# A change to a kernel

A Trainium2 kernel in raw Bass. Each change is traced through the code before it is run; then its result is given, and at the end why.

## The inputs

From the reference program:

~~~python
kernel_name = 'mk_decoder_preln_d1_seqx_r8_83f4bb'
~~~

The reference program's inputs, by name, type and shape:

~~~text
x: float32 [64, 64, 128]
ctx_768: float32 [64, 64, 96]
L0_attn_key: float32 [4, 256, 128]
L0_attn_value: float32 [4, 256, 128]
L0_attn_in_proj_weight: float32 [384, 128]
L0_attn_out_proj_weight: float32 [128, 128]
L0_xattn_Wq: float32 [128, 128]
L0_xattn_bq: float32 [128]
L0_xattn_Wk: float32 [96, 128]
L0_xattn_bk: float32 [128]
L0_xattn_Wv: float32 [96, 128]
L0_xattn_bv: float32 [128]
L0_xattn_W1: float32 [128, 256]
L0_xattn_b1: float32 [256]
L0_xattn_W2: float32 [256, 128]
L0_xattn_b2: float32 [128]
L0_ffn_wq: float32 [128, 128]
L0_ffn_wk: float32 [128, 128]
L0_ffn_wv: float32 [128, 128]
L0_ffn_wo: float32 [128, 128]
L0_ffn_w_router: float32 [128, 8]
L0_ffn_wg: float32 [8, 128, 384]
L0_ffn_wu: float32 [8, 128, 384]
L0_ffn_wd: float32 [8, 384, 128]
L0_ffn_g1: float32 [128]
L0_ffn_g2: float32 [128]
~~~

## The kernel

This version passes the check below. Parts that the changes do not touch are left out, as marked.

~~~python
from contextlib import ExitStack
import numpy as np
import concourse.bass as bass
from concourse import mybir
F32 = mybir.dt.float32
BF16 = mybir.dt.bfloat16
I32 = mybir.dt.int32
ALU = mybir.AluOpType
ACT = mybir.ActivationFunctionType
AX = mybir.AxisListType
P = 128
BATCH, SEQ, E, CE = 64, 64, 128, 96
HEADS, D = 16, 8
TOKENS = BATCH * SEQ
TILE, SUB = 512, 4
TILES = TOKENS // TILE
SUBS = TOKENS // P
EXPERTS, HIDDEN = 8, 384
HC = HIDDEN // P
FF = 256
W_GATE, W_UP, W_DOWN = 0, HIDDEN, 2 * HIDDEN
W_ALL = W_DOWN + HC * E
USED = (2 * TOKENS + EXPERTS * (P - 1)) // P
BLOCKS = USED + 1
UNROLL = 8
DUMMIES = USED - 2 * TOKENS // P
REGION = TOKENS // P + 1
ROW = E + 2
HELD = 4
SCALE = float(D) ** -0.5
VW = HEADS * (D + 1)
HALF = HEADS // 2
SLOTS = 4
GROUPS = HEADS // SLOTS
ROWS = P // GROUPS
QUARTER = P // 4
BANKS = 4
C_ID, C_ROT, C_LOW, C_COS, C_SIN, C_MASK, C_IOTA, C_BLK = 0, 128, 256, 384, 448, 512, 576, 584
C_ROW = C_BLK + BLOCKS
C_PAD = C_ROW + 2 * SUBS
C_ALL = C_PAD + EXPERTS + DUMMIES
N_FIRST_LOADS, N_LOADS = 3, 18
MOVED = 2 * SUB * 16
def slot_row(c):
    h, d = divmod(c, D)
    return h // SLOTS * ROWS + d * SLOTS + h % SLOTS
def by_slot(w):
    return w.rearrange("p (g k d) -> p g d k", g=GROUPS, d=D)
def in_slots(w):
    return w.rearrange("p (g d k) -> p g d k", g=GROUPS, d=D)
def constants():
# ... lines 52 to 64 left out
    c[:, C_COS:C_COS + SEQ] = np.tile(np.repeat(np.cos(emb).T, SLOTS, axis=0), (GROUPS, 1))
    c[:, C_SIN:C_SIN + SEQ] = np.tile(np.repeat(np.sin(emb).T, SLOTS, axis=0), (GROUPS, 1))
# ... lines 67 to 75 left out
SELF, CROSS, ROTARY = range(3)
KINDS = 3
JOBS = sorted(((t, k) for t in range(TILES) for k in range(KINDS)), key=lambda x: 3 * x[0] + 10 * x[1])
N_JOBS = len(JOBS)
TILE_OF, KIND_OF = [t for t, _ in JOBS], [k for _, k in JOBS]
JOB_OF = {x: n for n, x in enumerate(JOBS)}
DISTANCE = 4
assert all(JOB_OF[t, k + 1] - JOB_OF[t, k] >= DISTANCE for t in range(TILES) for k in range(KINDS - 1))
STEPS = {
    2: {SELF: (((), ("st",)), ((), ("ap",)), ((), ("xT",)), (("k",), ())),
        CROSS: (((), ("st",)), ((), ("ap", "cT")), ((), ("k",)), ((), ("xT",))),
        ROTARY: (((), ("st",)), ((), ("ap",)), ((), ("xT",)), (("k",), ("kr", "ap3")))},
    1: {SELF: ((("q",), ("v",)), ((), ()), ((), ()), ((), ())),
        CROSS: ((("q",), ("v",)), ((), ()), ((), ()), ((), ())),
        ROTARY: ((("q",), ("qr",)), ((), ("v",)), ((), ()), ((), ()))},
    -1: {SELF: (((), ()), (("oT",), ("wo",)), ((), ()), ((), ())),
         CROSS: (((), ()), (("oT",), ("h0",)), (("h1",), ()), (("ff",), ())),
         ROTARY: (((), ()), (("oT",), ("wo", "st2")), ((), ("ap2",)), ((), ("hT",)))},
    -2: {SELF: (((), ()), ((), ()), ((), ()), ((), ())),
         CROSS: (((), ()), ((), ()), ((), ()), ((), ())),
         ROTARY: (((), ("lg",)), ((), ("rk",)), ((), ("s0",)), ((), ("s1",)))},
    -3: {SELF: (((), ()), ((), ()), ((), ()), ((), ())),
         CROSS: (((), ()), ((), ()), ((), ()), ((), ())),
         ROTARY: (((), ()), ((), ("s2", "s3")), ((), ()), ((), ()))},
}
MOVES = ("s0", "s1", "s2", "s3")
NOT_ON_PE = ("st", "ap", "ap3", "st2", "ap2") + MOVES
def steps_at(n, p, place):
    for away in (-3, -2, -1, 1, 2):
        if 0 <= n + away < N_JOBS:
            for name in STEPS[away][KIND_OF[n + away]][p][place]:
                yield name, n + away
def first_steps():
    for name in ("st", "ap", "xT", "k", "q", "v"):
        yield name, 0
    for name in ("st", "ap", "xT", "k"):
        yield name, 1
def last_steps():
    last = N_JOBS - 1
    yield "lg", last - 1
    yield "s2", last - 2
    yield "s3", last - 2
    yield "oT", last
    yield "wo", last
    yield "rk", last - 1
    yield "st2", last
    yield "ap2", last
    for name in MOVES:
        yield name, last - 1
    for name in ("hT", "lg", "rk") + MOVES:
        yield name, last
def walk(steps, scores, shift, attend, exps):
    for n in range(N_JOBS):
        for p in range(SUB):
            following = (n, p + 1) if p < SUB - 1 else (n + 1, 0)
            if following[0] < N_JOBS:
                scores(*following)
                shift(*following)
            steps(steps_at(n, p, 0))
            if p > 0:
                attend(n, p - 1)
            elif n > 0:
                attend(n - 1, SUB - 1)
            exps(n, p)
            steps(steps_at(n, p, 1))
    attend(N_JOBS - 1, SUB - 1)
    steps(last_steps())
class Use:
    def __init__(self, c):
        self.c, self.bank = c, c % BANKS
    def filled(self):
        return self.c + 1
    def drained(self):
        return self.c // BANKS + 1
def count_uses():
    uses, norms = {}, {}
    def new(key):
        uses[key] = Use(len(uses))
    def steps(items):
        for name, n in items:
            if name in ("st", "st2"):
                norms[name, n] = len(norms) + 1
            if name not in NOT_ON_PE:
                new((name, n))
    def exps(n, p):
        for g in range(2):
            new(("tr", n, p, g))
# ... lines 163 to 165 left out
USES, NORMS = count_uses()
THIRDS = {m: 0 for m in range(-1, len(NORMS) + 1)}
# ... lines 168 to 170 left out
N_USES = len(USES)
def wait(eng, sem, value):
    if value > 0:
        eng.wait_ge(sem, value)
def build(nc, a, out):
    with ExitStack() as ctx:
        _build(nc, ctx, a, out)
def _build(nc, ctx, a, out):
    def sb(name, shape, dt=F32):
        return ctx.enter_context(nc.sbuf_tensor(name, shape, dt))
    def sem(name):
        return ctx.enter_context(nc.semaphore(name))
    const = sb("const", [P, C_ALL])
# ... lines 184 to 217 left out
    h1T = sb("h1T", [P, 2, TILE])
    hT = sb("hT", [P, TILE])
    qT = [sb(f"qT{r}", [P, TILE]) for r in range(2)]
    kS = [sb(f"kS{r}", [P, TILE]) for r in range(2)]
    room = [sb(f"room{r}", [P, HEADS * TILE]) for r in range(2)]
    xs = [room[0][:, HALF * TILE + t * TILE:HALF * TILE + (t + 1) * TILE].rearrange("p (s e) -> p s e", s=SUB)
          for t in range(TILES)]
    rope = room[1][:, HALF * TILE:(HALF + 4) * TILE].rearrange("p (k t) -> p k t", k=4)
    kbd = [room[r][:, 0:SLOTS * TILE].rearrange("p (h t) -> p h t", h=SLOTS) for r in range(2)]
    vbd = [sb(f"vbd{r}", [P, 2 * SUB * VW]) for r in range(2)]
    shifted = [sb(f"shifted{r}", [P, HEADS, SEQ]) for r in range(2)]
    probsT = [sb(f"probsT{r}", [P, HEADS // 2, P]) for r in range(2)]
    rmax = [sb(f"rmax{r}", [P, HEADS]) for r in range(2)]
    rden = [sb(f"rden{r}", [P, HEADS]) for r in range(2)]
    att = [sb(f"att{r}", [P, SUB, E]) for r in range(2)]
    ones = sb("ones", [P, P])
    warm = sb("warm", [P, 1])
    logits = sb("logits", [P, SUB, EXPERTS])
    top = sb("top", [P, 2, SUB])
    first_at = sb("first_at", [P, 2, SUB])
    less, keyed, second = [sb(name, [P, SUB, EXPERTS]) for name in ("less", "keyed", "second")]
    chosen = sb("chosen", [P, 2, SUB, EXPERTS])
    sel = sb("sel", [P, SUB, EXPERTS])
    carried = sb("carried", [P, SUB + 1, EXPERTS])
    at_expert = sb("at_expert", [P, 2, SUB, EXPERTS])
    pos_f = sb("pos_f", [P, 2, SUB])
    pos_i = [sb(f"pos_i{r}", [P, 2, SUB], I32) for r in range(2)]
    gap, w1st, wsum = [sb(name, [P, SUB]) for name in ("gap", "w1st", "wsum")]
    region_at = sb("region_at", [P, EXPERTS])
    last_row = sb("last_row", [P, EXPERTS])
    pad_at = sb("pad_at", [1, EXPERTS], I32)
    counts_i = sb("counts_i", [1, EXPERTS], I32)
    blocks_i = sb("blocks_i", [1, EXPERTS], I32)
    blocks_f = sb("blocks_f", [1, 4, EXPERTS])
    expert_at = sb("expert_at", [1, BLOCKS], I32)
    base_at = sb("base_at", [1, BLOCKS], I32)
    past = sb("past", [1, 2, BLOCKS, EXPERTS])
    past_sum = sb("past_sum", [1, 3, BLOCKS])
    pads = room[0][:, SLOTS * TILE:SLOTS * TILE + (EXPERTS + DUMMIES) * ROW].rearrange("p (k c) -> p k c", c=ROW)
    spare = room[1][:]
    def spare_pair(at, n):
        return [spare[:, at + r * n:at + (r + 1) * n] for r in range(2)]
    xb = [spare[:, r * ROW:(r + 1) * ROW] for r in range(UNROLL)]
    yb_at = UNROLL * ROW
    yb = [spare[:, yb_at + r * P:yb_at + (r + 1) * P] for r in range(UNROLL)]
    xbT_at = yb_at + UNROLL * P
    xbT = spare_pair(xbT_at, P)
    th, hh = [spare_pair(xbT_at + 2 * P + 2 * k * HIDDEN, HIDDEN) for k in range(2)]
# ... lines 266 to 269 left out
    moved_dram = nc.dram_tensor("moved_dram", [(EXPERTS * REGION + DUMMIES) * P, ROW], F32).ap()
    y_dram = nc.dram_tensor("y_dram", [2 * TOKENS + (EXPERTS + DUMMIES) * P, E], F32).ap()
    banks = ctx.enter_context(nc.psum_tensor("ps_s", [P, GROUPS, 512], F32))
    ps_s = banks[:, :, 0:SLOTS * SEQ].rearrange("p g (k s) -> p g k s", k=SLOTS)
    ring = [ctx.enter_context(nc.psum_tensor(f"ring{r}", [P, 512], F32)) for r in range(BANKS)]
# ... lines 275 to 293 left out
    ring_filled = sem("ring_filled")
    ring_drained = [sem(f"ring_drained{r}") for r in range(BANKS)]
# ... lines 296 to 306 left out
    sel_ready = sem("sel_ready")
    gap_ready = sem("gap_ready")
    weight_ready = sem("weight_ready")
    doubled = sem("doubled")
    rows_known = sem("rows_known")
# ... lines 312 to 314 left out
    pads_known = sem("pads_known")
# ... lines 316 to 319 left out
    y_stored = [sem(f"y_stored{r}") for r in range(UNROLL)]
    xbT_filled, xbT_copied = sem("xbT_filled"), sem("xbT_copied")
    gu_filled, tanh_ready, gated, h_ready = sem("gu_filled"), sem("tanh_ready"), sem("gated"), sem("h_ready")
    w_copied = sem("w_copied")
    y_filled, y_copied = sem("y_filled"), sem("y_copied")
    PARTS = 8
    y_loaded = [sem(f"y_loaded{t}") for t in range(PARTS)]
    first_added = sem("first_added")
    summed = sem("summed")
    stored = sem("stored")
    def used(*key):
        return USES[key]
    chain = [0]
    def in_turn(dve, ins):
        chain[0] += 1
        ins.then_inc(dve_chain, 1)
        dve.wait_ge(dve_chain, chain[0])
    def choose_dve(dve, n):
        V, t, u = nc.vector, TILE_OF[n], used("lg", n)
        iota = const[:, C_IOTA:C_IOTA + EXPERTS].unsqueeze(1).broadcast_to([P, SUB, EXPERTS])
        def wide(x):
            return x.unsqueeze(2).broadcast_to([P, SUB, EXPERTS])
        dve.wait_ge(ring_filled, u.filled())
        V.tensor_copy(logits[:], ring[u.bank][:, 0:SUB * EXPERTS].rearrange("p (s e) -> p s e", s=SUB))\
         .then_inc(ring_drained[u.bank], 1)
        dve.wait_ge(ring_drained[u.bank], u.drained())
        for k, src in enumerate((logits, second)):
            in_turn(dve, V.reduce_max(top[:, k, :], src[:], AX.X))
            in_turn(dve, V.tensor_tensor(less[:], src[:], wide(top[:, k, :]), ALU.is_lt))
            in_turn(dve, V.scalar_tensor_tensor(keyed[:], less[:], float(EXPERTS), iota, ALU.mult, ALU.add))
            in_turn(dve, V.tensor_reduce(first_at[:, k, :], keyed[:], AX.X, ALU.min))
            in_turn(dve, V.tensor_tensor(chosen[:, k], iota, wide(first_at[:, k, :]), ALU.is_equal))
            if k == 0:
                in_turn(dve, V.scalar_tensor_tensor(second[:], chosen[:, 0], -1e30, logits[:], ALU.mult, ALU.add))
        wait(dve, weight_ready, t)
        V.tensor_tensor(gap[:], top[:, 1, :], top[:, 0, :], ALU.subtract).then_inc(gap_ready, 1)
        V.tensor_copy(carried[:, 0, :], region_at[:] if t == 0 else carried[:, SUB, :])
        in_turn(dve, V.tensor_tensor(sel[:], chosen[:, 0], chosen[:, 1], ALU.add))
        for s in range(SUB):
            add = V.tensor_tensor(carried[:, s + 1, :], carried[:, s, :], sel[:, s, :], ALU.add)
            if s < SUB - 1:
                in_turn(dve, add)
            else:
                add.then_inc(sel_ready, 1)
    def place_dve(dve, n):
        V, t, u = nc.vector, TILE_OF[n], used("rk", n)
        dve.wait_ge(ring_filled, u.filled())
        rank = ring[u.bank][:, 0:SUB * EXPERTS].rearrange("p (s e) -> p s e", s=SUB)
        if t == TILES - 1:
            in_turn(dve, V.tensor_copy(last_row[:], ring[u.bank][:, SUB * EXPERTS:(SUB + 1) * EXPERTS]))
        V.tensor_tensor(at_expert[:], chosen[:], rank.unsqueeze(1).broadcast_to([P, 2, SUB, EXPERTS]), ALU.mult)\
         .then_inc(ring_drained[u.bank], 1)
        dve.wait_ge(ring_drained[u.bank], u.drained())
        in_turn(dve, V.reduce_sum(pos_f[:], at_expert[:], AX.X))
        r = t % 2
        wait(dve, rows_moved[r], MOVED * (t // 2))
        V.tensor_copy(pos_i[r][:], pos_f[:])
        rows = const[:, C_ROW:C_ROW + 2 * SUBS].rearrange("p (k s) -> p k s", k=2)[:, :, t * SUB:(t + 1) * SUB]
        V.tensor_copy(moved[r][:].bitcast(I32)[:, :, :, E], rows)
        dve.wait_ge(weight_ready, t + 1)
        in_turn(dve, V.tensor_scalar(wsum[:], w1st[:], 2.0, 2.0, ALU.mult, ALU.add))
        in_turn(dve, V.reciprocal(moved[r][:, 0, :, E + 1], wsum[:]))
        V.tensor_tensor(moved[r][:, 1, :, E + 1], w1st[:], moved[r][:, 0, :, E + 1], ALU.mult).then_inc(rows_known, 1)
    def tables_dve(dve):
        V = nc.vector
        V.tensor_copy(pad_at[:], last_row[0:1, :]).then_inc(pads_known, 1)
        in_turn(dve, V.tensor_scalar(counts_i[:], last_row[0:1, :], float(P - 1), None, ALU.add))
        in_turn(dve, V.tensor_scalar(blocks_i[:], counts_i[:], 7, None, ALU.logical_shift_right))
        in_turn(dve, V.tensor_copy(blocks_f[:, 3, :], blocks_i[:]))
        first = const[0:1, C_IOTA:C_IOTA + EXPERTS]
        in_turn(dve, V.scalar_tensor_tensor(blocks_f[:, 3, :], first, -float(REGION), blocks_f[:, 3, :],
                                            ALU.mult, ALU.add))
        a0, b0 = 3, 0
        for k in (1, 2, 4):
            V.tensor_copy(blocks_f[:, b0, 0:k], blocks_f[:, a0, 0:k])
            in_turn(dve, V.tensor_tensor(blocks_f[:, b0, k:], blocks_f[:, a0, k:], blocks_f[:, a0, 0:EXPERTS - k],
                                         ALU.add))
            a0, b0 = b0, 1 - b0
        ends = blocks_f[:, a0, :]
        in_turn(dve, V.tensor_scalar(blocks_f[:, 2, :], blocks_f[:, 3, :], -1.0, float(REGION), ALU.mult, ALU.add))
        block = const[0:1, C_BLK:C_BLK + BLOCKS]
        def wide(x):
            return x.unsqueeze(1).broadcast_to([1, BLOCKS, EXPERTS])
        in_turn(dve, V.tensor_tensor(past[:, 0], block.unsqueeze(2).broadcast_to([1, BLOCKS, EXPERTS]), wide(ends),
                                     ALU.is_ge))
        V.reduce_sum(past_sum[:, 0], past[:, 0], AX.X)
        in_turn(dve, V.tensor_tensor(past[:, 1], past[:, 0], wide(blocks_f[:, 2, :]), ALU.mult))
        in_turn(dve, V.reduce_sum(past_sum[:, 1], past[:, 1], AX.X))
        V.tensor_scalar(expert_at[:], past_sum[:, 0], float(EXPERTS - 1), float(W_ALL), ALU.min, ALU.mult)
        in_turn(dve, V.tensor_tensor(past_sum[:, 2], past_sum[:, 1], block, ALU.add))
        V.tensor_scalar(base_at[:], past_sum[:, 2], float(P), None, ALU.mult).then_inc(experts_known, 1)
    def blocks(step):
        for j in range(USED):
            step(*divmod(j, UNROLL))
    def later(eng, sem_, value):
        if value > 0:
            eng.wait_ge(sem_, value)
    def there(i, c):
        return 0 <= i * UNROLL + c < USED
# ... lines 419 to 422 left out
    def experts_sp(sp):
        sp.wait_ge(pads_known, 1)
        for e in range(EXPERTS):
            at = sp.value_load(pad_at[0:1, e:e + 1], min_val=0, max_val=(EXPERTS * REGION - 1) * P)
            sp.dma_start(moved_dram[bass.ds(at, P), :], pads[:, e, :]).then_inc(pads_stored, 16)
        sp.wait_ge(experts_known, 1)
        for r in range(2):
            sp.wait_ge(rows_moved[r], MOVED * TILES // 2)
        sp.wait_ge(pads_stored, 16 * (EXPERTS + DUMMIES))
        for j in range(USED):
# ... lines 433 to 444 left out
        for t in range(TILES):
            sp.wait_ge(summed, t + 1)
            sp.dma_start(out_t[t], residual[:, t * SUB:(t + 1) * SUB, :]).then_inc(stored, 16)
        sp.wait_ge(stored, 16 * TILES)
    def experts_pool(pool):
        G = nc.gpsimd
        for j in range(USED):
            r = j % UNROLL
            pool.wait_ge(y_copied, j + 1)
            G.indirect_dma_start(out=y_dram, in_=yb[r], in_offset=None,
                                 out_offset=bass.IndirectOffsetOnAxis(ap=xb[r].bitcast(I32)[:, E:E + 1], axis=0))\
             .then_inc(y_stored[r], 16)
    def experts_pe(pe):
# ... lines 458 to 460 left out
        def expert(i, c):
            j = i * UNROLL + c
            at = expert_at[0:1, j:j + 1]
            return pe.value_load(at, min_val=0, max_val=(EXPERTS - 1) * W_ALL)
        def weights(at, column, n):
            span = (EXPERTS - 1) * W_ALL + n
            return w_exp[:].rearrange("p x c -> p (x c)")[:, column:column + span][:, bass.ds(at, n)]
        def rows_T(i, c):
            r = c % UNROLL
            pe.wait_ge(xb_loaded[r], (i + c // UNROLL) * 16 + 16)
            later(pe, xbT_copied, i * UNROLL + c)
            nc.tensor.transpose(x_bank, xb[r][:, 0:E], ident).then_inc(xbT_filled, 1)
        def gate_up(i, c):
            j, r = i * UNROLL + c, c % 2
            pe.wait_ge(xbT_copied, j + 1)
            pe.wait_ge(w_copied, j + 1)
            later(pe, h_ready, j - 1)
            for bank, column in ((g_bank, W_GATE), (u_bank, W_UP)):
                for k in range(HC):
                    w = w_held[c % HELD][:, column + k * P:column + (k + 1) * P]
                    last = mm(bank[r][:, k * P:(k + 1) * P], w, xbT[r], start=True, stop=True)
            last.then_inc(gu_filled, 1)
        def down(i, c, e):
            j, r = i * UNROLL + c, c % 2
            pe.wait_ge(h_ready, j + 1)
            later(pe, y_copied, j - 1)
            for k in range(HC):
                last = mm(y_bank[r], hh[r][:, k * P:(k + 1) * P], weights(e, W_DOWN + k * E, E),
                          start=(k == 0), stop=(k == HC - 1))
            last.then_inc(y_filled, 1)
# ... lines 491 to 495 left out
        def step(i, c):
            e = expert(i, c)
            if there(i, c + 3):
                rows_T(i, c + 3)
            if there(i, c + 2):
                gate_up(i, c + 2)
            down(i, c, e)
        blocks(step)
    def experts_act(act):
        def hold_weights(i, c):
            j = i * UNROLL + c
            at = expert_at[0:1, j:j + 1]
            e = act.value_load(at, min_val=0, max_val=(EXPERTS - 1) * W_ALL)
            span = (EXPERTS - 1) * W_ALL + W_DOWN
            w = w_exp[:].rearrange("p x c -> p (x c)")[:, 0:span][:, bass.ds(e, W_DOWN)]
            later(act, gu_filled, j - HELD + 1)
            nc.scalar.activation(w_held[c % HELD], w, ACT.Copy).then_inc(w_copied, 1)
        def rows_out(i, c):
            j = i * UNROLL + c
            act.wait_ge(xbT_filled, j + 1)
            later(act, gu_filled, j - 1)
            nc.scalar.activation(xbT[c % 2], x_bank, ACT.Copy).then_inc(xbT_copied, 1)
        def tanh(i, c):
            j, r = i * UNROLL + c, c % 2
            act.wait_ge(gu_filled, j + 1)
            later(act, h_ready, j - 1)
            nc.scalar.activation(th[r], g_bank[r], ACT.Tanh, scale=0.5).then_inc(tanh_ready, 1)
        act.wait_ge(experts_known, 1)
        act.wait_ge(gate_up_ready, 1)
        for c in range(3):
            hold_weights(0, c)
# ... lines 527 to 531 left out
        def step(i, c):
            if there(i, c + 3):
                rows_out(i, c + 3)
                hold_weights(i, c + 3)
            if there(i, c + 2):
                tanh(i, c + 2)
        blocks(step)
    def experts_dve(dve):
        V = nc.vector
        def gate(i, c):
            j, r = i * UNROLL + c, c % 2
            dve.wait_ge(tanh_ready, j + 1)
            V.scalar_tensor_tensor(th[r], th[r], 1.0, g_bank[r], ALU.add, ALU.mult).then_inc(gated, 1)
            later(dve, y_filled, j - 1)
            dve.wait_ge(gated, j + 1)
            V.tensor_tensor(hh[r], th[r], u_bank[r], ALU.mult).then_inc(h_ready, 1)
        def copy_y(i, c):
            r = c % UNROLL
            dve.wait_ge(y_filled, i * UNROLL + c + 1)
            later(dve, y_stored[r], (i + c // UNROLL) * 16)
            V.tensor_scalar(yb[r], y_bank[c % 2], xb[r][:, E + 1:E + 2], None, ALU.mult).then_inc(y_copied, 1)
        gate(0, 0)
        gate(0, 1)
        def step(i, c):
            if there(i, c + 2):
                gate(i, c + 2)
            copy_y(i, c)
        blocks(step)
    def combine_dve(dve):
        V = nc.vector
        dve.wait_ge(base_ready, TILES)
        y0, y1 = y_both
        for t in range(TILES):
            sl = slice(t * SUB, (t + 1) * SUB)
            dve.wait_ge(y_loaded[t], 32)
            V.tensor_tensor(y0[:, sl, :], y0[:, sl, :], residual[:, sl, :], ALU.add).then_inc(first_added, 1)
            dve.wait_ge(first_added, t + 1)
            V.tensor_tensor(residual[:, sl, :], y0[:, sl, :], y1[:, sl, :], ALU.add).then_inc(summed, 1)
    block = ctx.enter_context(nc.Block())
    x_t = a["x"].rearrange("b q e -> (b q) e").rearrange("(t s p) e -> t p s e", s=SUB, p=P)
    c_t = a["ctx_768"].rearrange("b q e -> (b q) e").rearrange("(t s p) e -> t p s e", s=SUB, p=P)
    out_t = out.rearrange("b q e -> (b q) e").rearrange("(t s p) e -> t p s e", s=SUB, p=P)
    def column(name, lo=0):
        return a[name][lo:lo + P].rearrange("(p o) -> p o", o=1)
    def nothing(n, p):
        pass
    @block.sync
    def _(sp):
        def load_x(t):
            sp.dma_start(xs[t], x_t[t]).then_inc(x_loaded[t], 16)
        def load_ctx(t):
            if t >= 2:
                sp.wait_ge(ring_filled, used("cT", JOB_OF[t - 2, CROSS]).filled())
            sp.dma_start(cin[t % 2][:], c_t[t]).then_inc(ctx_loaded[t % 2], 16)
        first = [(w_given[:, 0:3, :], a["L0_attn_in_proj_weight"].rearrange("(k p) e -> p k e", p=P)),
# ... lines 587 to 589 left out
        for dst, src in first:
            sp.dma_start(dst, src).then_inc(first_loaded, 16)
        load_x(1)
        loads = [(w_given_f[:, 0, :], a["L0_ffn_wq"]), (w_given_f[:, 1, :], a["L0_ffn_wk"]),
# ... lines 594 to 604 left out
        for dst, src in loads:
            sp.dma_start(dst, src).then_inc(weights_loaded, 16)
        def spread_keys(n):
            r = n % 2
# ... lines 609 to 612 left out
            if KIND_OF[n] == ROTARY:
                sp.wait_ge(k_rotated, TILE_OF[n] + 1)
            else:
                u = used("k", n)
                sp.wait_ge(ring_drained[u.bank], u.drained())
            for k in range(SLOTS):
                sp.dma_start(kbd[r][k:P:SLOTS, k, :], kS[r][k:P:SLOTS, :]).then_inc(kbd_loaded[r], 16)
        def store_dummies():
            sp.wait_ge(pads_ready, 1)
            for k in range(DUMMIES):
                rows = (EXPERTS * REGION + k) * P
                sp.dma_start(moved_dram[rows:rows + P, :], pads[:, EXPERTS + k, :]).then_inc(pads_stored, 16)
        def load_experts():
            sp.dma_start(w_exp[:, :, W_GATE:W_UP], a["L0_ffn_wg"].rearrange("x p h -> p x h"))\
              .then_inc(experts_loaded, 16)
            sp.dma_start(w_exp[:, :, W_UP:W_DOWN], a["L0_ffn_wu"].rearrange("x p h -> p x h"))\
              .then_inc(experts_loaded, 16)
            for k in range(HC):
                sp.dma_start(w_exp[:, :, W_DOWN + k * E:W_DOWN + (k + 1) * E],
                             a["L0_ffn_wd"][:, k * P:(k + 1) * P, :].rearrange("x p e -> p x e"))\
                  .then_inc(experts_loaded, 16)
# ... lines 634 to 651 left out
    def _(pe):
        mm = nc.tensor.matmul
        setup = banks[:, 2, :].rearrange("p (k c) -> p k c", c=P)
        def setup_first():
            pe.wait_ge(first_loaded, 16 * N_FIRST_LOADS)
            for k in range(4):
                last = nc.tensor.transpose(setup[:, k, :], w_given[:, k, :], ident)
            last.then_inc(setup_filled, 1)
            pe.wait_ge(setup_drained, 1)
        def setup_rotated():
# ... lines 662 to 672 left out
            pe.wait_ge(setup_drained, 3)
        def transposes(ps_g, src, rows=P):
            for s in range(SUB):
                last = nc.tensor.transpose(ps_g[0:rows, s * P:(s + 1) * P], src[:, s, :], ident)
            return last
        def values(ps_g, src, w):
            halves = w.rearrange("p (k q d) -> p q k d", q=2, d=D)
            for b in range(2 * SUB):
                for q in range(2):
                    o = ps_g[SEQ * q:SEQ * q + SEQ, b * SEQ:(b + 1) * SEQ].rearrange("p (k d) -> p k d", d=D)
                    last = mm(o, src[:, b * SEQ:(b + 1) * SEQ], halves[:, q], start=True, stop=True)
            return last
        def drained(u):
            pe.wait_ge(ring_drained[u.bank], u.drained())
        def free(u):
            wait(pe, ring_drained[u.bank], u.drained() - 1)
        def use(name, n):
            if name in NOT_ON_PE:
# ... lines 691 to 694 left out
            if name == "xT":
                pe.wait_ge(normed, NORMS["st", n])
            elif name == "hT":
                pe.wait_ge(normed, NORMS["st2", n])
            elif name == "cT":
                pe.wait_ge(ctx_loaded[t % 2], 16 * (t // 2 + 1))
# ... lines 701 to 709 left out
            elif name == "rk":
                pe.wait_ge(sel_ready, t + 1)
                pe.wait_ge(pool_const, 2)
            else:
# ... lines 714 to 749 left out
            else:
# ... lines 751 to 753 left out
                last = mm(ps_g[:], w, (cT if kind == CROSS and name == "k" else xT)[:], start=True, stop=True)
            last.then_inc(ring_filled, 1)
        def scores(n, p):
            pair, r = n * SUB + p, n % 2
            causal = KIND_OF[n] != CROSS
            wait(pe, centered, pair)
            if causal:
                for j in range(GROUPS // 2):
# ... lines 762 to 766 left out
            if p == 0:
                pe.wait_ge(kbd_loaded[r], 16 * SLOTS * (n // 2 + 1))
                if KIND_OF[n] == ROTARY:
                    pe.wait_ge(q_rotated, TILE_OF[n] + 1)
                else:
                    drained(used("q", n))
# ... lines 773 to 779 left out
        def transpose_scores(n, p):
            pe.wait_ge(centered, n * SUB + p + 1)
            flat = shifted[p % 2][:].rearrange("p h k -> p (h k)")
            for g in range(2):
                u = used("tr", n, p, g)
                free(u)
                for k in range(4):
                    c = (4 * g + k) * P
                    last = nc.tensor.transpose(ring[u.bank][:, k * P:(k + 1) * P], flat[:, c:c + P], ident)
                last.then_inc(ring_filled, 1)
        def attend(n, p):
            r, u = n % 2, used("att", n, p)
# ... lines 792 to 796 left out
            for k in range(HEADS // 2):
                c = 2 * (D + 1) * k
                for quarter in range(4):
                    rows = slice(QUARTER * quarter, QUARTER * quarter + QUARTER)
                    at = (2 * p + quarter // 2) * VW + c
                    last = mm(ring[u.bank][rows, c:c + 2 * (D + 1)], probsT[p % 2][:, k, rows],
                              vbd[r][:, at:at + 2 * (D + 1)], start=True, stop=True)
            last.then_inc(ring_filled, 1)
        def steps(items):
            for name, n in items:
                use(name, n)
# ... lines 808 to 813 left out
        for r in range(BANKS):
            pe.wait_ge(ring_drained[r], (N_USES - r + BANKS - 1) // BANKS)
        experts_pe(pe)
    @block.scalar
    def _(act):
        def exps(n, p):
            pair = n * SUB + p
            if pair >= 2:
                act.wait_ge(ring_filled, used("att", *divmod(pair - 2, SUB)).filled())
            for g in range(2):
                u = used("tr", n, p, g)
                act.wait_ge(ring_filled, u.filled())
                nc.scalar.activation(probsT[p % 2][:, 4 * g:4 * g + 4, :],
                                     ring[u.bank][:].rearrange("p (k c) -> p k c", c=P), ACT.Exp, scale=SCALE)\
                  .then_inc(ring_drained[u.bank], 1)
        def apply(n):
            m, t, kind = NORMS["st", n], TILE_OF[n], KIND_OF[n]
            act.wait_ge(factors_ready, m)
            r = m % 2
            for s in range(SUB):
                bias = shift[r][:, 1 if kind == ROTARY else 0, s:s + 1]
                scale = (rboth if kind == ROTARY else rstd)[r][:, s:s + 1]
                last = nc.scalar.activation(xh[:, s, :], xs[t][:, s, :], ACT.Identity, bias=bias, scale=scale)
            last.then_inc(normed, 1)
        def apply_third(n):
            m, t = NORMS["st", n], TILE_OF[n]
            r = m % 2
            for s in range(SUB):
                last = nc.scalar.activation(fres[t % 4][:, s, :], xs[t][:, s, :], ACT.Identity,
                                            bias=shift[r][:, 0, s:s + 1], scale=rstd[r][:, s:s + 1])
            last.then_inc(third_rows, 1)
        def apply_rms(n):
            m, t = NORMS["st2", n], TILE_OF[n]
            act.wait_ge(factors_ready, m)
            wait(act, rows_moved[t % 2], MOVED * (t // 2))
            for s in range(SUB):
                last = nc.scalar.activation(hn[t % 2][:, s, :], hres[:, s, :], ACT.Copy, scale=rstd[m % 2][:, s:s + 1])
            last.then_inc(normed, 1)
        def values_out(u, n):
            act.wait_ge(ring_filled, u.filled())
            v = vbd[n % 2][:].rearrange("p (k c) -> p k c", c=2 * (D + 1))
            ps = ring[u.bank][:].rearrange("p (k c) -> p k c", c=D)
            for q in range(2):
                rows = slice(SEQ * q, SEQ * q + SEQ)
                last = nc.scalar.activation(v[rows, :, q * (D + 1):q * (D + 1) + D], ps[rows], ACT.Copy)
            last.then_inc(ring_drained[u.bank], 1)
        def use(name, n):
            kind, r = KIND_OF[n], n % 2
            if name == "ap":
                apply(n)
            elif name == "ap2":
                apply_rms(n)
            elif name == "ap3":
                apply_third(n)
            elif name == "rk":
                act.wait_ge(gap_ready, TILE_OF[n] + 1)
                nc.scalar.activation(w1st[:], gap[:], ACT.Exp).then_inc(weight_ready, 1)
            if name in MOVES or name in ("st", "ap", "ap3", "st2", "ap2", "wo", "ff", "lg", "rk", "qr", "kr") or (kind == ROTARY and name in ("q", "k")):
                return
            u = used(name, n)
            if name == "v":
                values_out(u, n)
                return
            if name == "k":
                wait(act, kbd_loaded[r], 16 * SLOTS * (n // 2))
            act.wait_ge(ring_filled, u.filled())
            ps_g = ring[u.bank]
            if name == "xT":
                ins = nc.scalar.activation(xT[:], ps_g[:], ACT.Copy)
            elif name == "cT":
                ins = nc.scalar.activation(cT[:], ps_g[0:CE, :], ACT.Copy)
            elif name == "oT" and kind == CROSS:
                ins = nc.scalar.activation(oT[:], ps_g[:], ACT.Identity, bias=cols[:, 2:3])
            elif name == "oT":
                ins = nc.scalar.activation(oT[:], ps_g[:], ACT.Copy)
            elif name == "hT":
# ... lines 890 to 896 left out
            elif name == "k":
                ins = (nc.scalar.activation(kS[r][:], ps_g[:], ACT.Identity, bias=bias_qk[:, 1:2]) if kind == CROSS
                       else nc.scalar.activation(kS[r][:], ps_g[:], ACT.Copy))
            ins.then_inc(ring_drained[u.bank], 1)
        def steps(items):
            for name, n in items:
                use(name, n)
        act.wait_ge(small_ready, 1)
        nc.scalar.activation(warm[:], small[:, 0:1], ACT.Exp)
        act.wait_ge(x_loaded[0], 16)
        first = first_steps()
        for name, n in first:
            use(name, n)
            if name == "ap":
                break
        act.wait_ge(setup_filled, 1)
        given = banks[:, 2, :].rearrange("p (k c) -> p k c", c=P)
        for k in range(2):
            nc.scalar.activation(in_slots(w_a[:, k, :]), by_slot(given[:, k, :]), ACT.Copy)
        nc.scalar.activation(w_a[:, 2:4, :], given[:, 2:4, :], ACT.Copy).then_inc(setup_drained, 1)
        act.wait_ge(pool_const, 1)
        steps(first)
        act.wait_ge(weights_loaded, 16 * N_LOADS)
        turned = banks[:, 2, 0:2 * P].rearrange("p (k c) -> p k c", c=P)
        act.wait_ge(setup_filled, 2)
        nc.scalar.activation(bias_qk[:], banks[:, 2, 2 * P:2 * P + 2], ACT.Copy)
        nc.scalar.activation(w_turned[:], turned, ACT.Copy).then_inc(setup_drained, 1)
        act.wait_ge(setup_filled, 3)
        nc.scalar.activation(w_f[:, 3:5, :], turned, ACT.Copy).then_inc(setup_drained, 1)
        walk(steps, nothing, nothing, nothing, exps)
        act.wait_ge(experts_loaded, 16 * (2 + HC))
        nc.scalar.activation(w_exp[:, :, 0:W_DOWN], w_exp[:, :, 0:W_DOWN], ACT.Copy, scale=cols[:, 6:7])\
          .then_inc(gate_up_ready, 1)
        experts_act(act)
    @block.vector
    def _(dve):
        V = nc.vector
        def shift_scores(n, p):
            pair = n * SUB + p
            dve.wait_ge(scores_ready, pair + 1)
            V.reduce_max(rmax[p % 2][:].rearrange("p (g k) -> p g k", g=GROUPS), ps_s, AX.X).then_inc(rmax_ready, 1)
            if pair >= 2:
                dve.wait_ge(ring_filled, used("tr", *divmod(pair - 2, SUB), 1).filled())
            dve.wait_ge(rmax_ready, pair + 1)
            V.tensor_tensor(shifted[p % 2][:].rearrange("p (g k) s -> p g k s", g=GROUPS), ps_s,
                            rmax[p % 2][:].rearrange("p (g k) -> p g k", g=GROUPS).unsqueeze(3)
                            .broadcast_to([P, GROUPS, SLOTS, SEQ]), ALU.subtract)\
             .then_inc(centered, 1)
        def normalise(n, p):
            r, u = n % 2, used("att", n, p)
            dve.wait_ge(ring_filled, u.filled())
            o = ring[u.bank][:, 0:VW].rearrange("p (h c) -> p h c", h=HEADS)
            V.reciprocal(rden[p % 2][:], o[:, :, D]).then_inc(rden_ready, 1)
            dve.wait_ge(rden_ready, n * SUB + p + 1)
            V.tensor_tensor(att[r][:, p, :].rearrange("p (h d) -> p h d", h=HEADS), o[:, :, 0:D],
                            rden[p % 2][:].unsqueeze(2).broadcast_to([P, HEADS, D]), ALU.mult)\
             .then_inc(ring_drained[u.bank], 1)
        def stats_of(m, src):
            wait(dve, mv_ready, m - 1)
            for s in range(SUB):
                last = V.bn_stats(stats[:, s, :], src[:, s, :])
            last.then_inc(stats_ready, 1)
            wait(dve, factors_ready, m - 2)
            dve.wait_ge(stats_ready, m)
            for s in range(SUB):
                last = V.bn_aggr(mv[m % 2][:, s, :], stats[:, s, :])
            last.then_inc(mv_ready, 1)
        def table(c):
            return const[:, c:c + SEQ].unsqueeze(1).broadcast_to([P, 2 * SUB, SEQ])
        def by_seq(ap):
            return ap.rearrange("p (b q) -> p b q", q=SEQ)
        def use(name, n):
            kind, t = KIND_OF[n], TILE_OF[n]
            if name == "st":
                if kind == SELF:
                    dve.wait_ge(x_loaded[t], 16)
                else:
                    u = used("wo" if kind == CROSS else "ff", JOB_OF[t, kind - 1])
                    dve.wait_ge(ring_drained[u.bank], u.drained())
                stats_of(NORMS["st", n], xs[t])
            elif name == "st2":
                u = used("wo", n)
                dve.wait_ge(ring_drained[u.bank], u.drained())
                stats_of(NORMS["st2", n], hres)
            elif name == "lg":
                choose_dve(dve, n)
            elif name == "rk":
                place_dve(dve, n)
            elif name in ("wo", "ff", "qr", "kr") or (kind == ROTARY and name in ("q", "k")):
                u = used(name, n)
                if name == "ff":
                    dve.wait_ge(b2_added, t + 1)
                elif name == "wo" and kind == ROTARY:
                    wait(dve, base_ready, t)
                    dve.wait_ge(third_rows, t + 1)
                elif name in ("q", "qr"):
                    wait(dve, q_rotated, t)
                elif name in ("k", "kr"):
                    wait(dve, k_rotated, t)
                dve.wait_ge(ring_filled, u.filled())
                ps_g = ring[u.bank]
                drained = ring_drained[u.bank]
                by_sub = ps_g[:].rearrange("p (s e) -> p s e", s=SUB)
                if name == "ff" or name == "wo" and kind == SELF:
                    V.tensor_tensor(xs[t], by_sub, xs[t], ALU.add).then_inc(drained, 1)
                elif name == "wo":
                    V.tensor_tensor(hres[:], by_sub, fres[t % 4][:], ALU.add).then_inc(drained, 1)
                else:
                    k = ("q", "qr", "k", "kr").index(name)
                    V.tensor_tensor(by_seq(rope[:, k, :]), by_seq(ps_g[:]), table(C_SIN if k % 2 else C_COS), ALU.mult)\
                     .then_inc(drained, 1)
        def steps(items):
            for name, n in items:
                use(name, n)
# ... lines 1011 to 1018 left out
        V.tensor_copy(identb[:], ident)
        V.tensor_copy(maskb[:], const[:, C_MASK:C_MASK + SEQ]).then_inc(casts_ready, 1)
        V.tensor_scalar(region_at[:], const[:, C_IOTA:C_IOTA + EXPERTS], float(REGION), None, ALU.mult)
        steps(first)
# ... lines 1023 to 1028 left out
        V.tensor_scalar(w_f[:, 2, :], w_f[:, 2, :], cols[:, 5:6], None, ALU.mult)
        V.tensor_scalar(w_r[:], w_r[:], cols[:, 6:7], None, ALU.mult).then_inc(const_ready, 1)
        shift_scores(0, 0)
        dve.wait_ge(pads_zero, 1)
        V.tensor_copy(pads.bitcast(I32)[:, :, E], const[:, C_PAD:C_PAD + EXPERTS + DUMMIES]).then_inc(pads_ready, 1)
        walk(steps, nothing, shift_scores, normalise, nothing)
        tables_dve(dve)
# ... lines 1036 to 1038 left out
    def _(pool):
        G = nc.gpsimd
# ... lines 1041 to 1046 left out
        count = [0]
        def step(out_, x, y, op, last=None):
            wait(pool, pool_step, count[0])
            ins = G.tensor_tensor(out_, x, y, op)
            ins.then_inc(pool_step, 1)
            count[0] = count[0] + 1
            if last is not None:
                pool.wait_ge(pool_step, count[0])
                pool.sem_inc(last, 1)
        def layer_norm(m, both):
            r = m % 2
            var, mean = mv[r][:, :, 1], mv[r][:, :, 0]
            pool.wait_ge(mv_ready, m)
            wait(pool, normed, m - 2)
            wait(pool, third_rows, THIRDS[m - 2])
            step(pt[:, 0, :], var, eps5, ALU.add)
            step(rstd[r][:], pt[:, 0, :], neg_half, ALU.pow)
# ... lines 1064 to 1073 left out
        def rms(m):
            r = m % 2
            var, mean = mv[r][:, :, 1], mv[r][:, :, 0]
            pool.wait_ge(mv_ready, m)
            wait(pool, normed, m - 2)
            wait(pool, third_rows, THIRDS[m - 2])
            step(pt[:, 0, :], mean, mean, ALU.mult)
            step(pt[:, 1, :], pt[:, 0, :], var, ALU.add)
            step(pt[:, 2, :], pt[:, 1, :], eps6, ALU.add)
            step(rstd[r][:], pt[:, 2, :], neg_half, ALU.pow, factors_ready)
        def use(name, n):
# ... lines 1085 to 1089 left out
            elif name == "ap" and kind == CROSS:
                pool.wait_ge(normed, NORMS["st", n])
                G.tensor_tensor(xs[t], xs[t], b2[:].unsqueeze(1).broadcast_to([P, SUB, E]),
                                ALU.add).then_inc(b2_added, 1)
            elif name == "ap2":
                G.tensor_tensor(xs[t], hres[:], xs[t], ALU.add).then_inc(base_ready, 1)
                pool.wait_ge(normed, NORMS["st2", n])
                wait(pool, rows_moved[t % 2], MOVED * (t // 2))
                G.tensor_copy(moved[t % 2][:, 1, :, 0:E], hn[t % 2]).then_inc(doubled, 1)
            elif name in MOVES:
                s = MOVES.index(name)
                pool.wait_ge(rows_known, t + 1)
                pool.wait_ge(doubled, t + 1)
                for k in range(2):
# ... lines 1104 to 1106 left out
            elif name in ("qr", "kr"):
                u = used(name, n)
                pool.wait_ge(ring_drained[u.bank], u.drained())
                if name == "kr":
                    wait(pool, kbd_loaded[r], 16 * SLOTS * (n // 2))
                    G.tensor_tensor(kS[r][:], rope[:, 2, :], rope[:, 3, :], ALU.add).then_inc(k_rotated, 1)
                else:
                    G.tensor_tensor(qT[r][:], rope[:, 0, :], rope[:, 1, :], ALU.add).then_inc(q_rotated, 1)
        def steps(items):
            for name, n in items:
                use(name, n)
# ... lines 1118 to 1140 left out
INPUTS = ["x", "ctx_768", "L0_attn_in_proj_weight", "L0_attn_out_proj_weight",
# ... lines 1142 to 1145 left out
def kernel(**inputs):
# ... lines 1147 to 1153 left out
    args = {n[3:]: nc.dram_tensor(n, v.shape, _mybir.dt.from_np(v.dtype), kind="ExternalInput").ap()
            for n, v in arrays.items()}
    out = nc.dram_tensor("out", (BATCH, SEQ, E), F32, kind="ExternalOutput").ap()
# ... lines 1157 to 1160 left out
~~~

## The check

Each version is built for the chip and then run in the instruction-level simulator with its race detector on. The run must end, and the outputs must be finite and agree with the reference within bounds. A version can fail by a data race, a semaphore race, a deadlock, NaN or inf, wrong values, a read of memory that it has not written, or a refusal by the build. The simulator fills memory that was never written with NaN and refuses most reads of bytes that still belong to an earlier tile.

## Change 1, to the kernel above

~~~diff
--- before.py
+++ after.py
@@ -5,6 +5,7 @@
 F32 = mybir.dt.float32
 BF16 = mybir.dt.bfloat16
 I32 = mybir.dt.int32
+U32 = mybir.dt.uint32
 ALU = mybir.AluOpType
 ACT = mybir.ActivationFunctionType
 AX = mybir.AxisListType
@@ -93,13 +94,14 @@
          ROTARY: (((), ()), (("oT",), ("wo", "st2")), ((), ("ap2",)), ((), ("hT",)))},
     -2: {SELF: (((), ()), ((), ()), ((), ()), ((), ())),
          CROSS: (((), ()), ((), ()), ((), ()), ((), ())),
-         ROTARY: (((), ("lg",)), ((), ("rk",)), ((), ("s0",)), ((), ("s1",)))},
+         ROTARY: (((), ("lg",)), (("c0",), ("c1", "c2")), ((), ("rk",)), (("pl",), ("s0",)))},
     -3: {SELF: (((), ()), ((), ()), ((), ()), ((), ())),
          CROSS: (((), ()), ((), ()), ((), ()), ((), ())),
-         ROTARY: (((), ()), ((), ("s2", "s3")), ((), ()), ((), ()))},
+         ROTARY: ((("s1",), ("s2",)), (("s3",), ()), ((), ()), ((), ()))},
 }
 MOVES = ("s0", "s1", "s2", "s3")
-NOT_ON_PE = ("st", "ap", "ap3", "st2", "ap2") + MOVES
+CHOICE = ("c0", "c1", "c2")
+NOT_ON_PE = ("st", "ap", "ap3", "st2", "ap2", "pl") + CHOICE + MOVES
 def steps_at(n, p, place):
     for away in (-3, -2, -1, 1, 2):
         if 0 <= n + away < N_JOBS:
@@ -112,18 +114,20 @@
         yield name, 1
 def last_steps():
     last = N_JOBS - 1
-    yield "lg", last - 1
-    yield "s2", last - 2
-    yield "s3", last - 2
     yield "oT", last
     yield "wo", last
-    yield "rk", last - 1
+    yield "lg", last - 1
     yield "st2", last
     yield "ap2", last
-    for name in MOVES:
+    for name in MOVES[1:]:
+        yield name, last - 2
+    for name in CHOICE + ("rk", "pl"):
         yield name, last - 1
-    for name in ("hT", "lg", "rk") + MOVES:
+    for name in ("hT", "lg") + CHOICE + ("rk", "pl"):
         yield name, last
+    for n in (last - 1, last):
+        for name in MOVES:
+            yield name, n
 def walk(steps, scores, shift, attend, exps):
     for n in range(N_JOBS):
         for p in range(SUB):
@@ -233,9 +237,9 @@
     ones = sb("ones", [P, P])
     warm = sb("warm", [P, 1])
     logits = sb("logits", [P, SUB, EXPERTS])
-    top = sb("top", [P, 2, SUB])
-    first_at = sb("first_at", [P, 2, SUB])
-    less, keyed, second = [sb(name, [P, SUB, EXPERTS]) for name in ("less", "keyed", "second")]
+    top = sb("top", [P, SUB, EXPERTS])
+    found = sb("found", [P, SUB, EXPERTS], U32)
+    found_f = sb("found_f", [P, 2, SUB])
     chosen = sb("chosen", [P, 2, SUB, EXPERTS])
     sel = sb("sel", [P, SUB, EXPERTS])
     carried = sb("carried", [P, SUB + 1, EXPERTS])
@@ -244,7 +248,7 @@
     pos_i = [sb(f"pos_i{r}", [P, 2, SUB], I32) for r in range(2)]
     gap, w1st, wsum = [sb(name, [P, SUB]) for name in ("gap", "w1st", "wsum")]
     region_at = sb("region_at", [P, EXPERTS])
-    last_row = sb("last_row", [P, EXPERTS])
+    rank = sb("rank", [P, SUB + 1, EXPERTS])
     pad_at = sb("pad_at", [1, EXPERTS], I32)
     counts_i = sb("counts_i", [1, EXPERTS], I32)
     blocks_i = sb("blocks_i", [1, EXPERTS], I32)
@@ -335,24 +339,24 @@
         ins.then_inc(dve_chain, 1)
         dve.wait_ge(dve_chain, chain[0])
     def choose_dve(dve, n):
-        V, t, u = nc.vector, TILE_OF[n], used("lg", n)
-        iota = const[:, C_IOTA:C_IOTA + EXPERTS].unsqueeze(1).broadcast_to([P, SUB, EXPERTS])
-        def wide(x):
-            return x.unsqueeze(2).broadcast_to([P, SUB, EXPERTS])
-        dve.wait_ge(ring_filled, u.filled())
-        V.tensor_copy(logits[:], ring[u.bank][:, 0:SUB * EXPERTS].rearrange("p (s e) -> p s e", s=SUB))\
-         .then_inc(ring_drained[u.bank], 1)
+        V, u = nc.vector, used("lg", n)
         dve.wait_ge(ring_drained[u.bank], u.drained())
-        for k, src in enumerate((logits, second)):
-            in_turn(dve, V.reduce_max(top[:, k, :], src[:], AX.X))
-            in_turn(dve, V.tensor_tensor(less[:], src[:], wide(top[:, k, :]), ALU.is_lt))
-            in_turn(dve, V.scalar_tensor_tensor(keyed[:], less[:], float(EXPERTS), iota, ALU.mult, ALU.add))
-            in_turn(dve, V.tensor_reduce(first_at[:, k, :], keyed[:], AX.X, ALU.min))
-            in_turn(dve, V.tensor_tensor(chosen[:, k], iota, wide(first_at[:, k, :]), ALU.is_equal))
-            if k == 0:
-                in_turn(dve, V.scalar_tensor_tensor(second[:], chosen[:, 0], -1e30, logits[:], ALU.mult, ALU.add))
+        for s in range(SUB):
+            last = V.max(out=top[:, s, :], in_=logits[:, s, :])
+        in_turn(dve, last)
+        for s in range(SUB):
+            last = V.max_index(out=found[:, s, :], in_max=top[:, s, :], in_values=logits[:, s, :])
+        in_turn(dve, last)
+    def hot_dve(dve, n):
+        V, t = nc.vector, TILE_OF[n]
+        in_turn(dve, V.tensor_copy(found_f[:], found[:, :, 0:2].rearrange("p s k -> p k s")))
         wait(dve, weight_ready, t)
-        V.tensor_tensor(gap[:], top[:, 1, :], top[:, 0, :], ALU.subtract).then_inc(gap_ready, 1)
+        V.tensor_tensor(gap[:], top[:, :, 1], top[:, :, 0], ALU.subtract).then_inc(gap_ready, 1)
+        iota = const[:, C_IOTA:C_IOTA + EXPERTS].unsqueeze(1).unsqueeze(1).broadcast_to([P, 2, SUB, EXPERTS])
+        in_turn(dve, V.tensor_tensor(chosen[:], iota, found_f[:].unsqueeze(3).broadcast_to([P, 2, SUB, EXPERTS]),
+                                     ALU.is_equal))
+    def carry_dve(dve, n):
+        V, t = nc.vector, TILE_OF[n]
         V.tensor_copy(carried[:, 0, :], region_at[:] if t == 0 else carried[:, SUB, :])
         in_turn(dve, V.tensor_tensor(sel[:], chosen[:, 0], chosen[:, 1], ALU.add))
         for s in range(SUB):
@@ -363,13 +367,9 @@
                 add.then_inc(sel_ready, 1)
     def place_dve(dve, n):
         V, t, u = nc.vector, TILE_OF[n], used("rk", n)
-        dve.wait_ge(ring_filled, u.filled())
-        rank = ring[u.bank][:, 0:SUB * EXPERTS].rearrange("p (s e) -> p s e", s=SUB)
-        if t == TILES - 1:
-            in_turn(dve, V.tensor_copy(last_row[:], ring[u.bank][:, SUB * EXPERTS:(SUB + 1) * EXPERTS]))
-        V.tensor_tensor(at_expert[:], chosen[:], rank.unsqueeze(1).broadcast_to([P, 2, SUB, EXPERTS]), ALU.mult)\
-         .then_inc(ring_drained[u.bank], 1)
         dve.wait_ge(ring_drained[u.bank], u.drained())
+        in_turn(dve, V.tensor_tensor(at_expert[:], chosen[:], rank[:, 0:SUB, :].unsqueeze(1)
+                                     .broadcast_to([P, 2, SUB, EXPERTS]), ALU.mult))
         in_turn(dve, V.reduce_sum(pos_f[:], at_expert[:], AX.X))
         r = t % 2
         wait(dve, rows_moved[r], MOVED * (t // 2))
@@ -382,8 +382,8 @@
         V.tensor_tensor(moved[r][:, 1, :, E + 1], w1st[:], moved[r][:, 0, :, E + 1], ALU.mult).then_inc(rows_known, 1)
     def tables_dve(dve):
         V = nc.vector
-        V.tensor_copy(pad_at[:], last_row[0:1, :]).then_inc(pads_known, 1)
-        in_turn(dve, V.tensor_scalar(counts_i[:], last_row[0:1, :], float(P - 1), None, ALU.add))
+        V.tensor_copy(pad_at[:], rank[0:1, SUB, :]).then_inc(pads_known, 1)
+        in_turn(dve, V.tensor_scalar(counts_i[:], rank[0:1, SUB, :], float(P - 1), None, ALU.add))
         in_turn(dve, V.tensor_scalar(blocks_i[:], counts_i[:], 7, None, ALU.logical_shift_right))
         in_turn(dve, V.tensor_copy(blocks_f[:, 3, :], blocks_i[:]))
         first = const[0:1, C_IOTA:C_IOTA + EXPERTS]
@@ -865,10 +865,22 @@
                 apply_rms(n)
             elif name == "ap3":
                 apply_third(n)
-            elif name == "rk":
-                act.wait_ge(gap_ready, TILE_OF[n] + 1)
-                nc.scalar.activation(w1st[:], gap[:], ACT.Exp).then_inc(weight_ready, 1)
-            if name in MOVES or name in ("st", "ap", "ap3", "st2", "ap2", "wo", "ff", "lg", "rk", "qr", "kr") or (kind == ROTARY and name in ("q", "k")):
+            elif name in ("lg", "rk"):
+                u, t = used(name, n), TILE_OF[n]
+                ps = ring[u.bank][:].rearrange("p (s e) -> p s e", e=EXPERTS)
+                if name == "lg":
+                    wait(act, sel_ready, t)
+                    act.wait_ge(ring_filled, u.filled())
+                    nc.scalar.activation(logits[:], ps[:, 0:SUB, :], ACT.Copy).then_inc(ring_drained[u.bank], 1)
+                else:
+                    wait(act, rows_known, t)
+                    act.wait_ge(ring_filled, u.filled())
+                    rows = SUB + 1 if t == TILES - 1 else SUB
+                    nc.scalar.activation(rank[:, 0:rows, :], ps[:, 0:rows, :], ACT.Copy)\
+                      .then_inc(ring_drained[u.bank], 1)
+                    act.wait_ge(gap_ready, t + 1)
+                    nc.scalar.activation(w1st[:], gap[:], ACT.Exp).then_inc(weight_ready, 1)
+            if name in MOVES or name in CHOICE or name in ("pl","st", "ap", "ap3", "st2", "ap2", "wo", "ff", "lg", "rk", "qr", "kr") or (kind == ROTARY and name in ("q", "k")):
                 return
             u = used(name, n)
             if name == "v":
@@ -978,9 +990,13 @@
                 u = used("wo", n)
                 dve.wait_ge(ring_drained[u.bank], u.drained())
                 stats_of(NORMS["st2", n], hres)
-            elif name == "lg":
+            elif name == "c0":
                 choose_dve(dve, n)
-            elif name == "rk":
+            elif name == "c1":
+                hot_dve(dve, n)
+            elif name == "c2":
+                carry_dve(dve, n)
+            elif name == "pl":
                 place_dve(dve, n)
             elif name in ("wo", "ff", "qr", "kr") or (kind == ROTARY and name in ("q", "k")):
                 u = used(name, n)
~~~

### Trace

1. The diff, in order.
 - `U32` is added, a dtype name only.
 - `STEPS[-2][ROTARY]` becomes lg at p0, c0/c1/c2 at p1, rk at p2, and pl then s0 at p3. `STEPS[-3][ROTARY]` becomes s1, s2 at p0 and s3 at p1.
 - `CHOICE` is added, and `NOT_ON_PE` gains pl and c0..c2.
 - `last_steps` is reordered.
 - Buffers: `top` is now [P,4,8]. `found` (uint32), `found_f` and `rank` are new. `first_at`, `less`, `keyed`, `second` and `last_row` are gone.
 - `choose_dve` is split into choose, `hot_dve` and `carry_dve`. It uses `V.max` and `V.max_index`.
 - `place_dve` reads `rank` from SBUF, and `tables_dve` reads `rank[0:1, SUB, :]`.
 - ACT `use` drains lg into `logits` and rk into `rank`.
 - DVE `use` dispatches c0, c1, c2 and pl.

2. Job numbers. Sort keys are 3t for SELF, 3t+10 for CROSS and 3t+20 for ROTARY. The largest keys are 26, 28, 29, 31, 32, 35, 38 and 41, which give jobs 16 to 23. ROTARY jobs are therefore 11, 14, 16, 18, 20, 21, 22 and 23 for tiles 0 to 7. The last job is 23 (tile 7), last-1 is 22 (tile 6), last-2 is 21 (tile 5).

3. Are all steps still issued once at the tail?
 - Job 20: its -2 steps run in job 22 and its -3 steps in job 23.
 - Job 21: lg, c0..c2, rk, pl and s0 run in job 23. s1..s3 are left to `last_steps`, which yields `MOVES[1:]` for last-2.
 - Job 22: oT, wo, st2, ap2 and hT run in job 23, and the rest is in `last_steps`.
 - Job 23 gets everything from oT on.
 Coverage is complete; order is a separate matter, taken in step 8.

4. Is `logits` safe? ACT writes it after `wait(act, sel_ready, t)`. sel_ready reaches t only when `carry_dve` of tile t-1 ends, which on DVE follows the `in_turn` of `max_index`. The new reader waits `dve.wait_ge(ring_drained[u.bank], u.drained())`, and ACT's copy makes that increment. Write and read are ordered both ways. `V.max` takes one row of 8 logits and gives 8 values, and `found` is uint32 of the same width. Every slice is written before `found[:, :, 0:2]` is read, with `in_turn` after the last of each group.

5. Are `top`, `gap` and `w1st` ordered?
 - The `gap` write waits for `weight_ready` of t, so ACT's earlier read is done.
 - Tile t+1's `V.max` overwrites `top` after `place_dve` of t, which waited `weight_ready, t + 1`. That follows gap_ready of t, so the reads of `top` are over.
 - ACT writes `w1st` and `rank` after `wait(act, rows_known, t)`, and the rows_known increment ends `place_dve` of t-1.
 These close.

6. Who writes `rank[:, SUB, :]`? For t = 7, `rows` is 5 and the ACT copy covers it. DVE's place waits ring_drained of that use before `tables_dve` runs, so it is written before it is read. The old `last_row` copy went with its wait on ring_filled; the ring_drained wait implies it, because ACT drains after filling. The same wait shows PE's matmul has finished, so `sel` and `carried` may be overwritten by the next tile. Part of PE's lg code is left out; nothing here depends on it.

7. Does the dispatch drop or double a name? ACT returns early for pl and `CHOICE`. DVE has no branch for lg or rk, so nothing runs there. PE skips the new names through `NOT_ON_PE`. Each ring use keeps one drain increment.

8. Does the tail order satisfy every wait on `rows_moved`? Its waiters are `place_dve`, ACT's `apply_rms` and Pool's `ap2`, all with `MOVED * (t // 2)`, where MOVED = 2*4*16 = 128 per tile.
 - Middle: ap2 of tile 5 (job 21) runs in job 22 and needs tile 3 (job 18), whose moves end in job 21. Satisfied.
 - ap2 of tile 6 (job 22) runs in job 23 at p2 and needs tile 4 (job 20). Its s1, s2 and s3 run in job 23 at p0, p0 and p1, just before. Satisfied.
 - ap2 of tile 7 (job 23) runs in `last_steps` and needs `rows_moved[1]` at 128 * 3 = 384, from tiles 1, 3 and 5 complete.

9. Where are tile 5's moves? s0 runs in job 23 at p3. The other three come from `for name in MOVES[1:]: yield name, last - 2`, which the new code places after `yield "ap2", last`. The old code yielded s2 and s3 of last-2 ahead of it.

10. Follow Pool's stream there. At ap2 it adds into `xs[t]`, waits on normed for st2 of tile 7, then runs `wait(pool, rows_moved[t % 2], MOVED * (t // 2))`, that is, until 384. Its next entries are s1, s2 and s3 of tile 5, in the `elif name in MOVES` branch of the same Pool function. The issuing lines are partly left out, but the branch and its `pool.wait_ge(rows_known, t + 1)` stand on Pool's program path after ap2. rows_moved[1] can hold at most 128 + 128 + 32 = 288, because a quarter of tile 5 has been moved. 288 < 384, and the missing 96 come from instructions behind the wait.

11. Does another engine release it? ACT's `apply_rms` for tile 7 has the same `wait(act, rows_moved[t % 2], MOVED * (t // 2))`, so ACT stops at 288 before it increments normed. Pool then already stops at its normed wait, still ahead of the three moves. No printed increment of `rows_moved[1]` comes from elsewhere, and each tile's total of 128 is exactly its 4 moves with 2 copies of 16. The cycle is closed: ACT waits for moves that Pool reaches only after ACT's normed.

12. Could something fail sooner? Steps 4 to 7 found the new accesses ordered and written first, and the buffer growth is small. `V.max` and `V.max_index` are legal as far as the lines show; the Trainium skill names FIND_INDEX_8 as an op that takes its matches through MATCH_VALUE_LOAD, and all operands are in SBUF.

13. Forecast: the certain fault, on every schedule, is the tail. ACT and Pool stop at tile 7's ap2 because three moves of tile 5 were placed behind it, and the kernel does not end.

Verdict before the run: it deadlocks (chance of passing: 4 in 100).

### Result

The version deadlocked.

~~~text
DeadlockException: Deadlock detected!
simulate(): machine quiescent with 11 timeline(s) still parked — deadlock:
  Core 0: ACT waits for PL, PL waits for ACT.
  Core 0: ACT is stuck at I-12843 (Activation, kernel.py:850): rows_moved1 (Sem150) is 288 and must be >= 384. PL I-17466 (DMACopy, kernel.py:1120) would add 16, but comes 4 instructions after I-17460, where PL is stuck; 13 more instructions would add to it.
  Core 0: PL is stuck at I-17460 (EventSemaphore, just before kernel.py:1114): normed (Sem137) is 31 and must be >= 32. ACT I-12846 (Activation, kernel.py:850) would add 1, but comes 3 instructions after I-12843, where ACT is stuck.
  Core 0: SP is stuck at I-254 (TensorLoad, kernel.py:426): pads_known (Sem153) is 0 and must be >= 1. DVE I-16098 (TensorCopy, kernel.py:385) would add 1, but comes 34 instructions after I-16044, where DVE is stuck.
  Core 0: PE is stuck at I-8656 (EventSemaphore, just before kernel.py:676): normed (Sem137) is 31 and must be >= 32. ACT I-12846 (Activation
~~~

## Trying a fix

Steps 9 to 11 found it: ACT's line 850 is `apply_rms` for tile 7, holding at 288 of 384 on rows_moved1, while PL waits for normed 32 ahead of the missing moves. The message is cut after PE. `MOVES[1:]` for `last - 2` must precede `yield "ap2", last`.

~~~diff
--- before.py
+++ after.py
@@ -115,4 +115,6 @@
 def last_steps():
     last = N_JOBS - 1
+    for name in MOVES[1:]:
+        yield name, last - 2
     yield "oT", last
     yield "wo", last
@@ -120,6 +122,4 @@
     yield "st2", last
     yield "ap2", last
-    for name in MOVES[1:]:
-        yield name, last - 2
     for name in CHOICE + ("rk", "pl"):
         yield name, last - 1
~~~

Pool now issues all 14 of the missing queue entries' share for tile 5, the 96 that rows_moved1 lacks, before tile 7's `ap2`; their rows_known and doubled waits were already passed by s0. Moves are in `NOT_ON_PE`, so ring numbering is unchanged. The later waits of tiles 6 and 7 follow in order. What remains is a fault in left-out PE or Pool lines, or in `V.max_index`, that the deadlock hid. Chance of passing: 87 in 100.

The patched version passed the check.

The run confirms that the order in `last_steps` was the fault; nothing was run on a chip. The patch cures it by order alone: no wait, count or part of the change is given up. Any place ahead of `yield "ap2", last` would likely do, though only the first was run. In the text of the try, "all 14" is false for tile 5: its missing moves are 6 copies of 16, which make 96; the other 8 belong to tile 7.

## Why change 1 failed

Each engine runs its stream in order, so an increment placed behind a wait, or behind a wait that depends on it, cannot satisfy that wait. The rule comes from the code and the message. Before the change, `yield "s2", last - 2` and `yield "s3", last - 2` stood ahead of `ap2`, and s1 ran inside job 23. A chip would hang too (not run): the Trainium skill's page on debugging hangs names unsatisfiable waits as a cause.

The trace in hindsight. Steps 9 to 11 decided it, and the message shows both halves of the cycle.

Step 8 is false in "Its waiters are `place_dve`, ACT's `apply_rms` and Pool's `ap2`, all with `MOVED * (t // 2)`". `experts_sp` also waits, with `MOVED * TILES // 2`, which is 128 * 8 // 2 = 512. Step 12 is false in "the buffer growth is small": the buffers that change take 8 + 8 + 96 + 8 = 120 four-byte values per partition before and 32 + 32 + 8 + 40 = 112 after, so they shrink.

The 16 per copy in step 11 rested on left-out lines; the message's "would add 16" confirms it. The patched version clears the tested doubts of steps 4 to 7 and 12 in the simulator only.

To carry over. When a software-pipelined schedule moves steps to a later job, expand the drain list per engine and check, for each semaphore wait in it, that the increments it needs are not issued behind that wait or behind a wait that depends on it.
